# A change to a kernel

A Trainium2 kernel in raw Bass. Each change is traced through the code before it is run; then its result is given, and at the end why.

## The inputs

From the reference program:

~~~python
kernel_name = 'mk_flamingo_gated_d1_seqx_r8_35eb1a'
~~~

The reference program's inputs, by name, type and shape:

~~~text
x: float32 [32, 128, 128]
ctx_1024: float32 [32, 128, 128]
g_xattn: float32 [1]
g_ffn: float32 [1]
L0_ffn_in_proj_w: float32 [384, 128]
L0_ffn_in_proj_b: float32 [384]
L0_ffn_out_proj_w: float32 [128, 128]
L0_ffn_out_proj_b: float32 [128]
L0_ffn_gate_w: float32 [8, 128]
L0_ffn_gate_b: float32 [8]
L0_ffn_expert_w: float32 [8, 128, 128]
L0_ffn_expert_b: float32 [8, 128]
L0_ffn_ln1_w: float32 [128]
L0_ffn_ln1_b: float32 [128]
L0_ffn_ln2_w: float32 [128]
L0_ffn_ln2_b: float32 [128]
~~~

## The kernel

This version passes the check below. Parts that the changes do not touch are left out, as marked.

~~~python
from contextlib import ExitStack
import numpy as np
import concourse.bass as bass
from concourse import mybir
ALU = mybir.AluOpType
ACT = mybir.ActivationFunctionType
AX_X = mybir.AxisListType.X
F32 = mybir.dt.float32
BF16 = mybir.dt.bfloat16
P = 128
B = 32
H = 16
D = P // H
HS = H // 2
NE = 8
HALF = NE // 2
G = 2
W = G * P
GROUPS = B // G
TILES = G * 4
HEADS = 4
RING = 4
PARTS = 3
SLOTS = 7
Q_PART = (0, 1, 0, 1, 0, 1, 2)
K_PART = (0, 1, 2, 0, 1, 2, 0)
STACK = SLOTS + 1
LAG = 13
AV_LAG = LAG + 2
U_COPY = AV_LAG + 4
U_TURN = U_COPY + 1
U_NORM = U_COPY + 2
U_ADD = U_COPY + 3
UNITS = 2 * GROUPS
SEQS = UNITS * G
LAST_TILE = UNITS * TILES
FIRST_SLOT = -3 * TILES
END_SLOT = LAST_TILE + AV_LAG + 8
AHEAD = 4
LATER = 24
LATE_STEP = 12
SCALE = float(D) ** -0.5
EPS = 1e-5
MASKED = -1e30
def gated_block_kernel(nc, x, ctx_in, g_x, g_f, wq_t, wk_t, wv_t, wo_t, bq, bk, bv, bo,
# ... lines 46 to 48 left out
    with es:
        def sb(name, shape, dt=F32):
            return es.enter_context(nc.sbuf_tensor(name, shape, dt))
        def sem(name):
            return es.enter_context(nc.semaphore(name))
# ... lines 54 to 64 left out
        l1wc = sb("l1wc", [P, 1]); l1bc = sb("l1bc", [P, 1])
        cost = sb("cost", [P, P]); sint = sb("sint", [P, P])
        gates = sb("gates_in", [P, 2]); tg = sb("tg", [P, 2])
        mhalf = sb("mhalf", [P, G])
        x_all = sb("x_all", [P, B, P]); c_all = sb("c_all", [P, B, P])
        xn2_all = sb("xn2_all", [P, B, P]); att_all = c_all
        qk = [sb(f"qk{i}", [P, HS, 2, W], BF16) for i in range(RING)]
        krow = sb("krow", [P, W], BF16)
        qrow = [sb(f"qrow{i}", [P, W], BF16) for i in range(2)]
        vaug = [sb(f"vaug{i}", [P, G, H, 48]) for i in range(RING)]
        stats = [sb(f"stats{i}", [P, G, 6]) for i in range(2)]; mv = [sb(f"mv{i}", [P, G, 2]) for i in range(2)]
        ve = [sb(f"ve{i}", [P, G]) for i in range(2)]; rstd = [sb(f"rstd{i}", [P, G]) for i in range(2)]
        xp = [sb(f"xp{i}", [P, G, P]) for i in range(2)]; cp = [sb(f"cp{i}", [P, G, P]) for i in range(2)]
        rc = sb("rc", [P, G, P]); rs = sb("rs", [P, G, P]); xr = sb("xr", [P, G, P])
        txr = sb("txr", [P, 2 * W])
        r32 = sb("r32", [P, 2 * W])
        part = [sb(f"part{i}", [P, 2 * PARTS, W], BF16) for i in range(2)]
        nm = [sb(f"nm{i}", [P, H]) for i in range(2)]
        mr = [sb(f"mr{i}", [P, H]) for i in range(2)]
        mst = [[sb(f"mst{y}{i}", [P, P], BF16) for i in range(2)] for y in range(2)]
        mts = [sb(f"mts{i}", [P, P], BF16) for i in range(2)]
        pt = [sb(f"pt{i}", [P, HEADS, P]) for i in range(4)]
        us = [sb(f"us{i}", [P, W]) for i in range(2)]
        rec = [sb(f"rec{i}", [P, H]) for i in range(2)]; ao = [sb(f"ao{i}", [P, P]) for i in range(2)]
        def ps(name, shape, dt=F32):
            return es.enter_context(nc.psum_tensor(name, shape, dt))
        s_bank = [ps(f"s_bank{i}", [P, 512]) for i in range(2)]
        st_bank = [ps(f"st_bank{i}", [P, 512]) for i in range(2)]
        u_bank = [ps(f"u_bank{i}", [P, 512]) for i in range(2)]
        t_bank = ps("t_bank", [P, 512])
        m_bank = ps("m_bank", [P, 512])
        m_bank_b = m_bank[:, :].bitcast(BF16)
        c_idf = sem("identity_loaded"); c_idb = sem("small_identity_loaded"); c_gates = sem("gates_loaded")
        c_tanh = sem("tanh_ready"); c_half = sem("exponent_set"); c_two = sem("two_best_set")
        c_mst = sem("max_stacks_set"); c_low = [sem(f"lower_set{i}") for i in range(RING)]; c_val = [sem(f"value_columns_set{i}") for i in range(RING)]
        c_late = sem("later_constants_loaded"); c_l2 = sem("last_norm_gated"); c_w = sem("weights_permuted")
        c_zero = sem("rows_zeroed"); c_mz = sem("max_stacks_zeroed"); c_rows = sem("constant_rows_set"); c_krow = sem("constant_rows_stacked")
        x_in = [sem(f"x_loaded{i}") for i in range(AHEAD)]
        stat = sem("stats"); rstd_s = sem("rstd_steps"); ln = sem("ln_applied"); ln2 = sem("ln_second_applied"); perm = sem("context_permuted")
        rope = sem("rope_steps"); vx = sem("x_values"); vy = sem("y_values")
        tr = sem("transposed"); txr_s = sem("y_inputs_t_copied"); proj = sem("y_qk_projected")
        vproj = sem("y_v_projected"); h0_s = sem("high_parts"); r_s = sem("rests_of_high")
        h1_s = sem("middle_parts"); h2_s = sem("low_parts")
        stk = [sem(f"stacks_written{i}") for i in range(RING)]; sc = sem("scores"); mx = sem("maxima")
        ms = sem("max_split_steps"); mt = sem("max_transposed"); mts_s = sem("max_t_copied")
        mrow = [sem(f"max_rows_written{b}") for b in range(2)]
        st = sem("scores_t"); ex = sem("exponentials"); av_s = sem("av")
        ucopy = sem("u_copied"); ut = sem("u_transposed"); rec_s = sem("reciprocal"); norm = sem("normalised")
        res = sem("x_residual_added"); biased = sem("attention_bias_added")
        def in_x(u):
            return 0 <= u < GROUPS
        def in_y(u):
            return GROUPS <= u < UNITS
        def is_seq(q):
            return 0 <= q < SEQS
        def seq_at(n, delay):
            q, r = divmod(n - delay, 4)
            return q if r == 0 and is_seq(q) else None
        def pair(t, u):
            g = u % GROUPS
            return t[:, g * G:(g + 1) * G, :]
        def one(t, q):
            return t[:, q % B, :]
        def stacked(u):
            return 16 * STACK * (u // RING + 1)
        def high_parts(u):
            return u + 1 if u < GROUPS else 2 * (u + 1) - GROUPS
        def rows_done(u):
            return (u + 1) * G if u < GROUPS else GROUPS * G + u - GROUPS + 1
        def row(sp, dst, src, semaphore):
            n = src.shape[0]
            sp.dma_start(dst, src.rearrange("(o n) -> o n", o=1).broadcast_to([dst.shape[0], n])
                         ).then_inc(semaphore, 16)
        def value_columns(engine, i):
            engine.memset(vaug[i][:, :, :, :], 0.0).then_inc(c_low[i], 1)
            engine.wait_ge(c_low[i], 1)
            engine.memset(vaug[i][:, :, :, 16 + D:17 + D], 1.0).then_inc(c_val[i], 1)
        def load_one(queue, u, dst, src):
            queue.dma_start(pair(dst, u), pair(src.rearrange("b s d -> s b d"), u)).then_inc(x_in[u % AHEAD], 16)
        def load_inputs(sp, u):
            if u >= AHEAD:
                sp.wait_ge(x_in[u % AHEAD], 32 * (u // AHEAD))
            load_one(sp, u, x_all, x)
            load_one(sp, u, c_all, ctx_in)
        def later_constants(sp, first, end):
# ... lines 150 to 170 left out
        def stack_parts(queue, u, last_part):
            i = u % RING
            for slot in range(SLOTS):
                rq, rk = Q_PART[slot], K_PART[slot]
                if max(rq, rk) == last_part:
                    queue.dma_start(qk[i][slot:P:8, :, :, :],
                                    part[u % 2][:, rq:PARTS + rk + 1:PARTS + rk - rq, :]).then_inc(stk[i], 16)
        def sp_attention(sp):
            for s in range(FIRST_SLOT // TILES, UNITS):
                u = s + 2
                if 0 <= u < UNITS:
# ... lines 182 to 189 left out
                    sp.wait_ge(h2_s, u + 1)
                    stack_parts(sp, u, 2)
                if AHEAD <= s + 7 < GROUPS:
                    load_inputs(sp, s + 7)
                if 0 <= s <= 8:
                    later_constants(sp, 2 * s, 2 * s + 2)
                elif 9 <= s <= 10:
                    later_constants(sp, 3 * s - 9, 3 * s - 6)
        def pool_attention(pool):
            def deviation(u):
                pool.wait_ge(stat, (u + 1) * 4)
                if u >= 2:
                    pool.wait_ge(ln, rows_done(u - 2))
                by = 1.0 / SCALE ** 2 if in_x(u) else 1.0
                pool.tensor_scalar(ve[u % 2][:, :], mv[u % 2][:, :, 1], by, EPS * by,
                                   ALU.mult, ALU.add).then_inc(rstd_s, 1)
                pool.wait_ge(rstd_s, u * 2 + 1)
                pool.tensor_tensor(rstd[u % 2][:, :], ve[u % 2][:, :], mhalf[:, :], ALU.pow).then_inc(rstd_s, 1)
            def second_row(u):
                pool.wait_ge(rstd_s, u * 2 + 2)
                pool.tensor_scalar(one(xn2_all, u * G + 1), one(x_all, u * G + 1), mv[u % 2][:, 1, 0:1],
                                   rstd[u % 2][:, 1:2], ALU.subtract, ALU.mult).then_inc(ln2, 1)
            def permute_context(u):
                pool.wait_ge(x_in[u % AHEAD], 32 * (u // AHEAD + 1))
                if u >= 2:
                    pool.wait_ge(tr, u - 1)
                pool.tensor_copy(cp[u % 2][:, :, :].rearrange("k b (x hs) -> k b x hs", hs=HS),
                                 pair(c_all, u).rearrange("k b (hs x) -> k b x hs", hs=HS)).then_inc(perm, 1)
            def rotate(u, step):
                k = (u - GROUPS) * 4
                pairs = pair(xn2_all, u).rearrange("q b (i e) -> q b i e", e=2)
                rot = rs[:, :, :].rearrange("q b (i e) -> q b i e", e=2)
                sg = sint[:, :].rearrange("q (i e) -> q i e", e=2)
                if step == 0:
                    pool.wait_ge(ln, rows_done(u))
                    pool.wait_ge(ln2, u - GROUPS + 1)
                    pool.wait_ge(rope, k)
                    pool.tensor_tensor(rc[:, :, :], pair(xn2_all, u), cost[:, :].unsqueeze(1).broadcast_to([P, G, P]),
                                       ALU.mult).then_inc(rope, 1)
                elif step <= 2:
                    e = step - 1
                    pool.tensor_tensor(rot[:, :, :, e], pairs[:, :, :, 1 - e],
                                       sg[:, :, e].unsqueeze(1).broadcast_to([P, G, P // 2]),
                                       ALU.mult).then_inc(rope, 1)
                else:
                    pool.wait_ge(rope, k + 3)
                    pool.wait_ge(tr, u)
                    pool.tensor_tensor(xr[:, :, :], rc[:, :, :], rs[:, :, :], ALU.add).then_inc(rope, 1)
            def add_attention_bias(u):
                pool.wait_ge(tr, u + 1)
                pool.tensor_tensor(pair(xn2_all, u), pair(xn2_all, u), bob[:, :].unsqueeze(1).broadcast_to([P, G, P]),
                                   ALU.add).then_inc(biased, 1)
            def middle_part(u):
                pool.wait_ge(r_s, high_parts(u))
                pool.tensor_scalar(part[u % 2][:, 1:2 * PARTS:PARTS, :], r32[:, :].rearrange("c (o t) -> c o t", o=2), 1.0, 0.0,
                                   ALU.mult, ALU.add).then_inc(h1_s, 1)
            def low_part(u):
                pool.wait_ge(h1_s, u + 1)
                pool.tensor_tensor(part[u % 2][:, 2:2 * PARTS:PARTS, :], r32[:, :].rearrange("c (o t) -> c o t", o=2),
                                   part[u % 2][:, 1:2 * PARTS:PARTS, :], ALU.subtract).then_inc(h2_s, 1)
            def max_split(q):
                b = q % 2
                to = mst[q >= B][b][:, :].rearrange("q (half p hs) -> q half p hs", half=2, hs=HS)
                whole = nm[b][:, :].rearrange("q (half hs) -> q half hs", half=2)
                rest = mr[b][:, :].rearrange("q (half hs) -> q half hs", half=2)
                pool.wait_ge(mx, 4 * q + 4)
                if q >= 2:
                    pool.wait_ge(mt, q - 1)
                pool.tensor_scalar(to[:, :, 0, :], whole, 1.0, 0.0, ALU.mult, ALU.add).then_inc(ms, 1)
                pool.wait_ge(ms, 4 * q + 1)
                pool.tensor_tensor(rest, whole, to[:, :, 0, :], ALU.subtract).then_inc(ms, 1)
                pool.wait_ge(ms, 4 * q + 2)
                pool.tensor_scalar(to[:, :, 1, :], rest, 1.0, 0.0, ALU.mult, ALU.add).then_inc(ms, 1)
                pool.wait_ge(ms, 4 * q + 3)
                pool.tensor_tensor(to[:, :, 2, :], rest, to[:, :, 1, :], ALU.subtract).then_inc(ms, 1)
            def add_residual(q):
                pool.wait_ge(norm, q + 1)
                pool.tensor_tensor(one(x_all, q), one(x_all, q), ao[q % 2][:, :], ALU.add).then_inc(res, 1)
            for n in range(FIRST_SLOT, END_SLOT):
                s, t = divmod(n, TILES)
# ... lines 270 to 300 left out
        def pe_attention(pe):
            def transpose_inputs(u):
                if in_x(u):
                    pe.wait_ge(ln, (u + 1) * G)
                    pe.wait_ge(perm, u + 1)
                    srcs = [xp[u % 2][:, 0, :], xp[u % 2][:, 1, :], cp[u % 2][:, 0, :], cp[u % 2][:, 1, :]]
                else:
                    pe.wait_ge(rope, (u - GROUPS + 1) * 4)
                    srcs = [xr[:, 0, :], xr[:, 1, :], one(xn2_all, u * G), one(xn2_all, u * G + 1)]
                if u > GROUPS:
                    pe.wait_ge(vy, u - GROUPS)
                elif u >= 1:
                    pe.wait_ge(r_s, high_parts(u - 1))
                for i, a in enumerate(srcs):
                    ins = pe.transpose(t_bank[:, i * P:(i + 1) * P], a, idf[:, :])
                ins.then_inc(tr, 1)
            def project(u):
                pe.wait_ge(txr_s, u - GROUPS + 1)
                pe.matmul(t_bank[:, 0:W], wqp[:, :], txr[:, 0:W], start=True, stop=True)
                pe.matmul(t_bank[:, W:2 * W], wkp[:, :], txr[:, 0:W], start=True, stop=True).then_inc(proj, 1)
            def project_v(u):
                pe.wait_ge(r_s, high_parts(u))
                for b in range(G):
                    ins = pe.matmul(t_bank[:, b * P:(b + 1) * P], txr[:, (G + b) * P:(G + b + 1) * P], wv[:, :],
                                    start=True, stop=True)
                ins.then_inc(vproj, 1)
            def triangle(bank, mask, block, half):
                rows = slice(64 * half, 64 * half + 64)
                outs = slice(64 * block, 64 * block + 64)
                to = bank[outs, :].rearrange("p (j k) -> p j k", j=HEADS)[:, :, outs]
                pe.matmul(to, idb[rows, rows], mask[rows, rows].unsqueeze(1).broadcast_to([64, HEADS, 64]),
                          start=True, stop=False, skip_group_check=True)
# ... lines 333 to 375 left out
            def av(m):
# ... lines 377 to 379 left out
                if t == 0:
                    if in_y(u):
                        pe.wait_ge(vy, u - GROUPS + 1)
                    else:
                        pe.wait_ge(vx, u + 1)
# ... lines 385 to 392 left out
            def transpose_max(q):
                pe.wait_ge(ms, 4 * q + 4)
                if q >= 1:
                    pe.wait_ge(mts_s, q)
                pe.transpose(m_bank_b[:, 0:P], mst[q >= B][q % 2][:, :], idb[:, :]).then_inc(mt, 1)
            def transpose_u(q):
                pe.wait_ge(ucopy, q + 1)
                for r in range(2):
                    ins = pe.transpose(u_bank[q % 2][:, W + r * P:W + (r + 1) * P], us[q % 2][:, r * P:(r + 1) * P],
                                       idf[:, :])
                ins.then_inc(ut, 1)
            for n in range(FIRST_SLOT, END_SLOT):
# ... lines 405 to 421 left out
                if q is not None:
                    transpose_u(q)
                if in_x(s + 2) and t == 1:
                    transpose_inputs(s + 2)
                if in_y(s + 2):
# ... lines 427 to 432 left out
        def act_attention(act):
            def high_part(u):
                if in_x(u):
                    act.wait_ge(tr, u + 1)
                else:
                    act.wait_ge(proj, u - GROUPS + 1)
                if u >= 2:
                    act.wait_ge(stk[(u - 2) % RING], stacked(u - 2))
                if in_x(u):
                    act.activation(part[u % 2][:, 0:2 * PARTS:PARTS, :],
                                   t_bank[:, :].rearrange("c (o t) -> c o t", o=2), ACT.Copy).then_inc(h0_s, 1)
                else:
                    for o, bias in enumerate((bqsc, bks)):
                        act.activation(part[u % 2][:, PARTS * o, :], t_bank[:, o * W:(o + 1) * W], ACT.Identity,
                                       bias=bias[:, :]).then_inc(h0_s, 1)
            def copy_inputs_t(u):
                act.wait_ge(tr, u + 1)
                if u > GROUPS:
                    act.wait_ge(vproj, u - GROUPS)
                act.activation(txr[:, :], t_bank[:, :], ACT.Copy).then_inc(txr_s, 1)
            def values(u):
                act.wait_ge(x_in[u % AHEAD], 32 * (u // AHEAD + 1))
                if u >= RING:
                    act.wait_ge(av_s, (u - RING + 1) * TILES)
                else:
                    act.wait_ge(c_val[u], 1)
                act.activation(vaug[u % RING][:, :, :, 16:16 + D],
                               pair(c_all, u).rearrange("k b (h d) -> k b h d", d=D), ACT.Copy).then_inc(vx, 1)
            def exp(m):
                act.wait_ge(st, m + 1)
                if m >= 4:
                    act.wait_ge(av_s, m - 3)
                act.activation(pt[m % 4][:, :, :].rearrange("k j q -> k (j q)"), st_bank[m % 2][:, :],
                               ACT.Exp).then_inc(ex, 1)
            def copy_max(q):
                act.wait_ge(mt, q + 1)
                if q >= 2:
                    act.wait_ge(mrow[q % 2], 16 * (q // 2))
                act.activation(mts[q % 2][:, :], m_bank_b[:, 0:P], ACT.Copy).then_inc(mts_s, 1)
                act.wait_ge(mts_s, q + 1)
                act.dma_start(qk[(q // G) % RING][SLOTS:P:8, :, 0, (q % G) * P:(q % G + 1) * P],
                              mts[q % 2][:, :]).then_inc(mrow[q % 2], 16)
            def copy_u(q):
                act.wait_ge(av_s, 4 * q + 4)
                if q >= 2:
                    act.wait_ge(ut, q - 1)
                act.activation(us[q % 2][:, :], u_bank[q % 2][:, 0:W], ACT.Copy).then_inc(ucopy, 1)
            for n in range(FIRST_SLOT, END_SLOT):
                s, t = divmod(n, TILES)
                if s == LATE_STEP and t == TILES - 1:
                    act.wait_ge(c_late, 16 * LATER)
                    for dst, src, by in ((wqp, wq, SCALE), (wkp, wk, 1.0)):
                        act.activation(dst[:, :].rearrange("i (half d hs) -> i half d hs", half=2, hs=HS),
                                       src[:, :].rearrange("i (d hs half) -> i half d hs", half=2, hs=HS),
                                       ACT.Copy, scale=by).then_inc(c_w, 1)
                    act.activation(bqsc[:, :], bqs[:, :], ACT.Copy, scale=SCALE).then_inc(c_w, 1)
                    act.wait_ge(c_w, 3)
                q = seq_at(n, 6)
                if q is not None:
                    copy_max(q)
                if 0 <= n - LAG < LAST_TILE:
                    exp(n - LAG)
                q = seq_at(n, U_COPY)
                if q is not None:
                    copy_u(q)
                if in_x(s) and t == 4:
                    values(s)
                if in_x(s + 2) and t == 2:
                    high_part(s + 2)
                if s + 2 == 0 and t == 4:
                    act.wait_ge(h1_s, 1)
                    stack_parts(act, 0, 1)
                if in_y(s + 2):
                    if t == 1:
                        copy_inputs_t(s + 2)
                    if t == 3:
                        high_part(s + 2)
        def dve_attention(dve):
            def statistics(u):
                if in_x(u):
                    dve.wait_ge(x_in[u % AHEAD], 32 * (u // AHEAD + 1))
                else:
                    dve.wait_ge(res, (u - GROUPS + 1) * G)
                if u >= 2:
                    dve.wait_ge(ln, rows_done(u - 2))
                if in_y(u - 2):
                    dve.wait_ge(ln2, u - 2 - GROUPS + 1)
                for b in range(G):
                    dve.bn_stats(stats[u % 2][:, b, :], one(x_all, u * G + b)).then_inc(stat, 1)
                dve.wait_ge(stat, u * 4 + 2)
                for b in range(G):
                    dve.bn_aggr(mv[u % 2][:, b, :], stats[u % 2][:, b, :]).then_inc(stat, 1)
            def normalised(u):
                dve.wait_ge(rstd_s, u * 2 + 2)
                if u >= 2:
                    dve.wait_ge(tr, u - 1)
                for b in range(G):
                    dve.tensor_scalar(xp[u % 2][:, b, :].rearrange("q (x hs) -> q x hs", hs=HS),
                                      one(x_all, u * G + b).rearrange("q (hs x) -> q x hs", hs=HS),
                                      mv[u % 2][:, b, 0:1], rstd[u % 2][:, b:b + 1],
                                      ALU.subtract, ALU.mult).then_inc(ln, 1)
            def first_row(u):
                dve.wait_ge(rstd_s, u * 2 + 2)
                dve.tensor_scalar(one(xn2_all, u * G), one(x_all, u * G), mv[u % 2][:, 0, 0:1],
                                  rstd[u % 2][:, 0:1], ALU.subtract, ALU.mult).then_inc(ln, 1)
            def rest_of_high(u):
                dve.wait_ge(h0_s, high_parts(u))
                if u >= 1:
                    dve.wait_ge(h2_s, u)
                if in_x(u):
                    dve.tensor_tensor(r32[:, :].rearrange("c (o t) -> c o t", o=2),
                                      t_bank[:, :].rearrange("c (o t) -> c o t", o=2),
                                      part[u % 2][:, 0:2 * PARTS:PARTS, :], ALU.subtract).then_inc(r_s, 1)
                else:
                    for o, bias in enumerate((bqsc, bks)):
                        dve.scalar_tensor_tensor(out=r32[:, o * W:(o + 1) * W], in0=t_bank[:, o * W:(o + 1) * W],
                                                 scalar=bias[:, 0:1], in1=part[u % 2][:, PARTS * o, :],
                                                 op0=ALU.add, op1=ALU.subtract).then_inc(r_s, 1)
            def values(u):
                dve.wait_ge(vproj, u - GROUPS + 1)
                dve.wait_ge(av_s, (u - RING + 1) * TILES)
                dve.tensor_tensor(vaug[u % RING][:, :, :, 16:16 + D],
                                  t_bank[:, 0:W].rearrange("k (b h d) -> k b h d", b=G, d=D),
                                  bvb[:, :].rearrange("k (h d) -> k h d", d=D).unsqueeze(1)
                                  .broadcast_to([P, G, H, D]), ALU.add).then_inc(vy, 1)
            def maxima(n):
                q, t = divmod(n, 4)
                r, half = t // 2, t % 2
                dve.wait_ge(sc, n + 1)
                if t == 0 and q >= 2:
                    dve.wait_ge(ms, 4 * (q - 2) + 4)
                first = HS * half + HEADS * r
                dve.tensor_reduce(nm[q % 2][:, first:first + HEADS],
                                  s_bank[n % 2][:, :].rearrange("q (j k) -> q j k", j=HEADS),
                                  AX_X, ALU.max, negate=True).then_inc(mx, 1)
            def normalise(q):
                b = q % 2
                view = u_bank[b][:, W:2 * W].rearrange("q (h w) -> q h w", w=16)
                dve.wait_ge(ut, q + 1)
                dve.reciprocal(rec[b][:, :], view[:, :, D]).then_inc(rec_s, 1)
                dve.wait_ge(rec_s, q + 1)
                rb = rec[b][:, :].unsqueeze(2).broadcast_to([P, H, D])
                if q >= B:
                    dve.tensor_tensor(one(att_all, q).rearrange("q (h d) -> q h d", d=D),
                                      view[:, :, 0:D], rb, ALU.mult).then_inc(norm, 1)
                else:
                    if q >= 2:
                        dve.wait_ge(res, q - 1)
                    dve.scalar_tensor_tensor(out=ao[b][:, :].rearrange("q (h d) -> q h d", d=D),
                                             in0=view[:, :, 0:D], scalar=tg[:, 0:1], in1=rb,
                                             op0=ALU.mult, op1=ALU.mult).then_inc(norm, 1)
            for n in range(FIRST_SLOT, END_SLOT):
                s, t = divmod(n, TILES)
                if n == TILES:
                    dve.wait_ge(c_tanh, 1)
                if s == LATE_STEP + 2 and t == 0:
                    dve.wait_ge(c_late, 16 * LATER)
                    dve.wait_ge(c_w, 3)
                if 0 <= n < LAST_TILE:
                    maxima(n)
                q = seq_at(n, U_NORM)
                if q is not None:
                    normalise(q)
                if in_x(s + 2):
                    if t == 0:
                        normalised(s + 2)
                    if t == 3:
                        rest_of_high(s + 2)
                if in_x(s + 3) and t == 4:
                    statistics(s + 3)
                if n == FIRST_SLOT + 5:
                    value_columns(dve, 0)
                if n == FIRST_SLOT + TILES + 2:
                    value_columns(dve, 1)
                if n == FIRST_SLOT + 2 * TILES + 2:
                    value_columns(dve, 2)
                if in_y(s + 4) and t == 5:
                    statistics(s + 4)
                if in_y(s + 3) and t == 1:
                    first_row(s + 3)
                if in_y(s + 2):
# ... lines 614 to 617 left out
        def rstd_of(pool, v_in, v_eps, r_out, semaphore, k):
            pool.tensor_scalar(v_eps, v_in, 1.0, EPS, ALU.mult, ALU.add).then_inc(semaphore, 1)
            pool.wait_ge(semaphore, k + 1)
            pool.tensor_tensor(r_out, v_eps, mhalf[:, :], ALU.pow).then_inc(semaphore, 1)
        def two(name, shape):
            return [sb(f"{name}{i}", shape) for i in range(2)]
        zat = two("z_att", [P, G, P])
        zo_t = two("z_att_t", [P, W])
# ... lines 626 to 647 left out
        GATE = 11
        ACC = G * HALF
        ALL = 1 + 2 * G
        FIN = 3
        def z_steps(body):
            for s in range(-1, GROUPS + 5):
                body(s, s)
        def in_z(c, lag):
            return 0 <= c - lag < GROUPS
        def zpair(t, g):
            return t[:, g * G:(g + 1) * G, :]
        def z_sp(sp):
            def body(s, c):
                if in_z(c, 4):
                    sp.wait_ge(z_fin, (s - 3) * FIN)
                    if c > 4:
                        sp.wait_ge(z_out, (s - 4) * 16)
                    sp.dma_start(out.rearrange("b s d -> s b d")[:, (s - 4) * G:(s - 3) * G, :],
                                 zo[(c - 4) % 2][:, :, :]).then_inc(z_out, 16)
            z_steps(body)
            sp.wait_ge(z_out, 16 * GROUPS)
        def z_pe(pe):
            def transpose_att(g, gc):
                i = gc % 2
                pe.wait_ge(z_at, g + 1)
                if gc >= 2:
                    pe.wait_ge(z_x1c, g - 1)
                for b in range(G):
                    ins = pe.transpose(t_bank[:, b * P:(b + 1) * P], zat[i][:, b, :], idf[:, :])
                ins.then_inc(z_ot, 1)
            def project(g, gc):
                i = gc % 2
                pe.wait_ge(z_otc, g + 1)
                if gc >= 1:
                    pe.wait_ge(z_h, (g - 1) * H1 + 1)
                for b in range(G):
                    dst = m_bank[:, b * P:(b + 1) * P]
                    ins = pe.matmul(dst, zo_t[i][:, b * P:(b + 1) * P], wo[:, :], start=True, stop=True)
                ins.then_inc(z_proj, 1)
            def transpose_n(g, gc):
                i = gc % 2
                pe.wait_ge(z_n, (g + 1) * G)
                for b in range(G):
                    ins = pe.transpose(t_bank[:, b * P:(b + 1) * P], zn[i][:, b, :], idf[:, :])
                ins.then_inc(z_nt, 1)
            def logits(g, gc):
                i = gc % 2
                pe.wait_ge(z_x1c, g + 1)
                if gc >= 1:
                    pe.wait_ge(z_gate, (g - 1) * GATE + 1)
                for b in range(G):
                    ins = pe.matmul(u_bank[1][:, b * NE:(b + 1) * NE], zx1t[i][:, b * P:(b + 1) * P], gwt[:, :],
                                    start=True, stop=True)
                ins.then_inc(z_lg, 1)
            def experts(g, gc, k):
                i = gc % 2
                if gc >= 1:
                    if k == 0:
                        pe.wait_ge(z_acc, g * ACC)
                    else:
                        pe.wait_ge(z_yg, g)
                for b in range(G):
                    ins = pe.matmul(e_bank[b][k][:, :], zx1t[i][:, b * P:(b + 1) * P],
                                    ewt[:, k * 512:(k + 1) * 512], start=True, stop=True)
                ins.then_inc(z_y[k], 1)
            def gates_t(g, gc):
                i = gc % 2
                pe.wait_ge(z_gate, (g + 1) * GATE)
                if gc >= 1:
                    pe.wait_ge(z_all, (g - 1) * ALL + 1)
                for b in range(G):
                    ins = pe.transpose(u_bank[0][0:NE, W + b * P:W + (b + 1) * P], zg[i][:, b, :], idf[:, :])
                ins.then_inc(z_gt, 1)
            def gated_sum(g, gc):
                i = gc % 2
                pe.wait_ge(z_gtc, g + 1)
                pe.wait_ge(z_yg, g + 1)
                for b in range(G):
                    dst = u_bank[0][:, b * P:(b + 1) * P]
                    pe.matmul(dst, zgt[i][:, b * P:(b + 1) * P], ebs[:, :], start=True, stop=False)
                    for e in range(HALF):
                        ins = pe.matmul(dst, idf[:, :], zyg[:, b, e, :], start=False, stop=e == HALF - 1)
                ins.then_inc(z_yb, 1)
# ... lines 731 to 747 left out
        def z_act(act):
            def fetch(g, gc):
                i = gc % 2
                if gc >= 2:
                    act.wait_ge(z_ot, g - 1)
                act.activation(zat[i][:, :, :], zpair(att_all, g), ACT.Copy).then_inc(z_at, 1)
            def copy_att(g, gc):
                i = gc % 2
                act.wait_ge(z_ot, g + 1)
                if gc >= 2:
                    act.wait_ge(z_proj, g - 1)
                act.activation(zo_t[i][:, :], t_bank[:, 0:W], ACT.Copy).then_inc(z_otc, 1)
            def copy_x1(g, gc):
                i = gc % 2
                act.wait_ge(z_nt, g + 1)
                if gc >= 2:
                    act.wait_ge(z_y[1], g - 1)
                act.activation(zx1t[i][:, :], t_bank[:, 0:W], ACT.Identity, bias=l1bc[:, :],
                               scale=l1wc[:, :]).then_inc(z_x1c, 1)
            def gates_exp(g, gc):
                act.wait_ge(z_gate, g * GATE + 2)
                for b in range(G):
                    ins = act.activation(zp[:, b, :], zl[:, b, :], ACT.Exp, bias=zm[:, b:b + 1])
                ins.then_inc(z_exp, 1)
            def copy_gates(g, gc):
                i = gc % 2
                act.wait_ge(z_gt, g + 1)
                if gc >= 2:
                    act.wait_ge(z_yb, g - 1)
                act.activation(zgt[i][:, :], u_bank[0][0:NE, W:2 * W], ACT.Copy).then_inc(z_gtc, 1)
            def gate_experts(g, gc):
                i = gc % 2
                act.wait_ge(z_gate, (g + 1) * GATE)
                act.wait_ge(z_y[1], g + 1)
                if gc >= 1:
                    act.wait_ge(z_yb, g)
                for b in range(G):
                    for e in range(HALF):
                        ins = act.activation(zyg[:, b, e, :], e_bank[b][1][:, e * P:(e + 1) * P], ACT.Copy,
                                             scale=zg[i][:, b, HALF + e:HALF + e + 1])
                ins.then_inc(z_yg, 1)
            def body(s, c):
                if in_z(c, 2):
                    gates_exp(s - 2, c - 2)
                if in_z(c, 0):
                    copy_att(s, c)
                if in_z(c, 1):
                    copy_x1(s - 1, c - 1)
                if in_z(c, -1):
                    fetch(s + 1, c + 1)
                if in_z(c, 2):
                    gate_experts(s - 2, c - 2)
                    copy_gates(s - 2, c - 2)
            z_steps(body)
        def z_dve(dve):
            def attention_sum(g, gc):
                i = gc % 2
                dve.wait_ge(z_proj, g + 1)
                dve.tensor_tensor(zh[i][:, :, :], m_bank[:, 0:W].rearrange("q (b d) -> q b d", b=G),
                                  zpair(xn2_all, g), ALU.add).then_inc(z_h, 1)
                dve.wait_ge(z_h, g * H1 + 1)
                for b in range(G):
                    dve.bn_stats(zst[i][:, b, :], zh[i][:, b, :]).then_inc(z_h, 1)
                dve.wait_ge(z_h, g * H1 + 1 + G)
                for b in range(G):
                    dve.bn_aggr(zmv[i][:, b, :], zst[i][:, b, :]).then_inc(z_h, 1)
            def normalise1(g, gc):
                i = gc % 2
                dve.wait_ge(z_rs, (g + 1) * 2)
                if gc >= 2:
                    dve.wait_ge(z_nt, g - 1)
                    dve.wait_ge(z_x1, (g - 2) * 2 + 1)
                for b in range(G):
                    dve.tensor_scalar(zn[i][:, b, :], zh[i][:, b, :], zmv[i][:, b, 0:1], zrs[i][:, b:b + 1],
                                      ALU.subtract, ALU.mult).then_inc(z_n, 1)
            per_seq = [P, G, NE]
            def shift_logits(g, gc):
                k = g * GATE
                dve.wait_ge(z_lg, g + 1)
                dve.tensor_tensor(zl[:, :, :], u_bank[1][:, 0:G * NE].rearrange("q (b e) -> q b e", b=G),
                                  gbb[:, :].unsqueeze(1).broadcast_to(per_seq), ALU.add).then_inc(z_gate, 1)
                dve.wait_ge(z_gate, k + 1)
                dve.tensor_reduce(zm[:, :], zl[:, :, :], AX_X, ALU.max, negate=True).then_inc(z_gate, 1)
            def gating(g, gc):
# ... lines 832 to 844 left out
                dve.wait_ge(z_gate, k + 9)
                dve.tensor_tensor(zt[:, :, :], zp[:, :, :], zq[:, :, :], ALU.subtract).then_inc(z_gate, 1)
                dve.wait_ge(z_gate, k + 10)
                dve.tensor_tensor(zg[i][:, :, :], zt[:, :, :], zr[:, :].unsqueeze(2).broadcast_to(per_seq),
                                  ALU.mult).then_inc(z_gate, 1)
            def experts(g, gc):
                i = gc % 2
# ... lines 852 to 857 left out
                for e in range(HALF):
                    for b in range(G):
                        if e >= 1:
                            dve.wait_ge(z_acc, k + (e - 1) * G + b + 1)
                        dve.scalar_tensor_tensor(
                            out=zacc[i][e % 2][:, b, :], in0=e_bank[b][0][:, e * P:(e + 1) * P],
                            scalar=zg[i][:, b, e:e + 1], in1=zacc[i][(e + 1) % 2][:, b, :] if e else zx1[i][:, b, :],
                            op0=ALU.mult, op1=ALU.add).then_inc(z_acc, 1)
            def all_experts(g, gc):
                k = g * ALL
# ... lines 868 to 879 left out
            def normalise2(g, gc):
                dve.wait_ge(z_rs2, (g + 1) * 2)
                if gc >= 1:
                    dve.wait_ge(z_fin, (g - 1) * FIN + 1)
                for b in range(G):
                    dve.tensor_scalar(zy[:, b, :], zsum[:, b, :], zmv2[:, b, 0:1], zrs2[:, b:b + 1],
                                      ALU.subtract, ALU.mult).then_inc(z_y2s, 1)
            def body(s, c):
                if in_z(c, 2):
# ... lines 889 to 901 left out
        def z_pool(pool):
            def x1(g, gc):
                i = gc % 2
                pool.wait_ge(z_n, (g + 1) * G)
                pool.tensor_tensor(zw[:, :, :], zn[i][:, :, :], l1w[:, :].unsqueeze(1).broadcast_to([P, G, P]),
                                   ALU.mult).then_inc(z_x1, 1)
                pool.wait_ge(z_x1, g * 2 + 1)
                if gc >= 2:
                    pool.wait_ge(z_acc, (g - 2) * ACC + G)
                pool.tensor_tensor(zx1[i][:, :, :], zw[:, :, :], l1b[:, :].unsqueeze(1).broadcast_to([P, G, P]),
                                   ALU.add).then_inc(z_x1, 1)
            def final(g, gc):
# ... lines 914 to 916 left out
                pool.tensor_tensor(zyw[:, :, :], zy[:, :, :], l2w[:, :].unsqueeze(1).broadcast_to([P, G, P]),
                                   ALU.mult).then_inc(z_fin, 1)
                pool.wait_ge(z_fin, k + 1)
                pool.tensor_tensor(zyb[:, :, :], zyw[:, :, :], l2b[:, :].unsqueeze(1).broadcast_to([P, G, P]),
                                   ALU.add).then_inc(z_fin, 1)
                pool.wait_ge(z_fin, k + 2)
                if gc >= 2:
                    pool.wait_ge(z_out, (g - 1) * 16)
                pool.tensor_tensor(zo[i][:, :, :], zyb[:, :, :], zpair(x_all, g), ALU.add).then_inc(z_fin, 1)
            def factor1(g, gc):
                i = gc % 2
                pool.wait_ge(z_h, (g + 1) * H1)
                if gc >= 2:
                    pool.wait_ge(z_n, (g - 1) * G)
                rstd_of(pool, zmv[i][:, :, 1], zve[i][:, :], zrs[i][:, :], z_rs, g * 2)
            def factor2(g, gc):
                pool.wait_ge(z_all, (g + 1) * ALL)
                rstd_of(pool, zmv2[:, :, 1], zve2[:, :], zrs2[:, :], z_rs2, g * 2)
            def body(s, c):
                if in_z(c, 4):
                    final(s - 4, c - 4)
                if in_z(c, 1):
                    x1(s - 1, c - 1)
                if in_z(c, 0):
                    factor1(s, c)
                if in_z(c, 3):
                    factor2(s - 3, c - 3)
            z_steps(body)
        e_bank = [[s_bank[0], s_bank[1]], [st_bank[0], st_bank[1]]]
        ROW_ZEROS = 3
        ROW_SETS = 10
        block = es.enter_context(nc.Block())
        @block.sync
        def _(sp):
            load_one(sp, 0, x_all, x)
            sp.dma_start(idf[:, :], ident).then_inc(c_idf, 16)
            load_one(sp, 1, x_all, x)
            sp.dma_start(idb[:, :], identb).then_inc(c_idb, 16)
            sp.wait_ge(c_rows, ROW_SETS)
            for i in range(RING):
                sp.dma_start(qk[i][SLOTS:P:8, :, 1, :], krow[:, :]).then_inc(c_krow, 16)
            for u in range(2, AHEAD):
                load_inputs(sp, u)
            sp_attention(sp)
            z_sp(sp)
        @block.gpsimd
        def _(pool):
# ... lines 964 to 973 left out
            for t in (l2w, l2b):
                pool.tensor_scalar(t[:, :], t[:, :], tg[:, 1:2], 0.0, ALU.mult, ALU.add).then_inc(c_l2, 1)
            pool.wait_ge(c_l2, 2)
            z_pool(pool)
        @block.tensor
        def _(pe):
            pe.wait_ge(c_idf, 16)
            pe_attention(pe)
            pe.wait_ge(norm, SEQS)
            pe.wait_ge(mts_s, SEQS)
            z_pe(pe)
        @block.scalar
        def _(act):
            load_one(act, 0, c_all, ctx_in)
            for k, g in enumerate((g_x, g_f)):
                row(act, gates[:, k:k + 1], g, c_gates)
            load_one(act, 1, c_all, ctx_in)
            act.wait_ge(c_gates, 32)
            act.activation(tg[:, :], gates[:, :], ACT.Tanh).then_inc(c_tanh, 1)
            act_attention(act)
            act.wait_ge(norm, SEQS)
            z_act(act)
        @block.vector
        def _(dve):
# ... lines 998 to 1007 left out
            dve_attention(dve)
            dve.wait_ge(biased, GROUPS)
            dve.wait_ge(c_two, 1)
            z_dve(dve)
def kernel(**inputs):
# ... lines 1013 to 1017 left out
    def rows_dh(w):
        return w.reshape((H, D) + w.shape[1:]).swapaxes(0, 1).reshape(w.shape)
    inv_freq = (1.0 / np.float32(10000.0) ** (np.arange(0, D, 2, dtype=np.float32) / np.float32(D))).astype(np.float32)
    angle = np.arange(P, dtype=np.float32)[:, None] * inv_freq[None, :]
    cos_t = np.tile(np.repeat(np.cos(angle), 2, axis=1), (1, H)).astype(np.float32)
    sign = np.tile(np.array([-1.0, 1.0], np.float32), D // 2)
    sin_t = np.tile(np.repeat(np.sin(angle), 2, axis=1) * sign, (1, H)).astype(np.float32)
# ... lines 1025 to 1039 left out
    for name, value in arrays.items():
        value = np.ascontiguousarray(value)
        feed[name] = value
        aps.append(nc.dram_tensor(name, value.shape, mybir.dt.from_np(value.dtype), kind="ExternalInput").ap())
    aps.append(nc.dram_tensor("out", (B, P, P), F32, kind="ExternalOutput").ap())
# ... lines 1045 to 1047 left out
~~~

## The check

Each version is built for the chip and then run in the instruction-level simulator with its race detector on. The run must end, and the outputs must be finite and agree with the reference within bounds. A version can fail by a data race, a semaphore race, a deadlock, NaN or inf, wrong values, a read of memory that it has not written, or a refusal by the build. The simulator fills memory that was never written with NaN and refuses most reads of bytes that still belong to an earlier tile.

## Change 1, to the kernel above

~~~diff
--- before.py
+++ after.py
@@ -74,6 +74,7 @@
         vaug = [sb(f"vaug{i}", [P, G, H, 48]) for i in range(RING)]
         stats = [sb(f"stats{i}", [P, G, 6]) for i in range(2)]; mv = [sb(f"mv{i}", [P, G, 2]) for i in range(2)]
         ve = [sb(f"ve{i}", [P, G]) for i in range(2)]; rstd = [sb(f"rstd{i}", [P, G]) for i in range(2)]
+        offset = [sb(f"offset{i}", [P, G]) for i in range(2)]
         xp = [sb(f"xp{i}", [P, G, P]) for i in range(2)]; cp = [sb(f"cp{i}", [P, G, P]) for i in range(2)]
         rc = sb("rc", [P, G, P]); rs = sb("rs", [P, G, P]); xr = sb("xr", [P, G, P])
         txr = sb("txr", [P, 2 * W])
@@ -100,7 +101,7 @@
         c_late = sem("later_constants_loaded"); c_l2 = sem("last_norm_gated"); c_w = sem("weights_permuted")
         c_zero = sem("rows_zeroed"); c_mz = sem("max_stacks_zeroed"); c_rows = sem("constant_rows_set"); c_krow = sem("constant_rows_stacked")
         x_in = [sem(f"x_loaded{i}") for i in range(AHEAD)]
-        stat = sem("stats"); rstd_s = sem("rstd_steps"); ln = sem("ln_applied"); ln2 = sem("ln_second_applied"); perm = sem("context_permuted")
+        stat = sem("stats"); rstd_s = sem("rstd_steps"); off_s = sem("offsets"); ln = sem("ln_applied"); ln2 = sem("ln_second_applied"); perm = sem("context_permuted")
         rope = sem("rope_steps"); vx = sem("x_values"); vy = sem("y_values")
         tr = sem("transposed"); txr_s = sem("y_inputs_t_copied"); proj = sem("y_qk_projected")
         vproj = sem("y_v_projected"); h0_s = sem("high_parts"); r_s = sem("rests_of_high")
@@ -205,6 +206,11 @@
                                    ALU.mult, ALU.add).then_inc(rstd_s, 1)
                 pool.wait_ge(rstd_s, u * 2 + 1)
                 pool.tensor_tensor(rstd[u % 2][:, :], ve[u % 2][:, :], mhalf[:, :], ALU.pow).then_inc(rstd_s, 1)
+                if in_x(u):
+                    pool.wait_ge(rstd_s, u * 2 + 2)
+                    for b in range(G):
+                        pool.tensor_scalar(offset[u % 2][:, b:b + 1], mv[u % 2][:, b, 0:1], rstd[u % 2][:, b:b + 1], -1.0,
+                                           ALU.mult, ALU.mult).then_inc(off_s, 1)
             def second_row(u):
                 pool.wait_ge(rstd_s, u * 2 + 2)
                 pool.tensor_scalar(one(xn2_all, u * G + 1), one(x_all, u * G + 1), mv[u % 2][:, 1, 0:1],
@@ -445,6 +451,15 @@
                     for o, bias in enumerate((bqsc, bks)):
                         act.activation(part[u % 2][:, PARTS * o, :], t_bank[:, o * W:(o + 1) * W], ACT.Identity,
                                        bias=bias[:, :]).then_inc(h0_s, 1)
+            def normalised(u):
+                act.wait_ge(off_s, (u + 1) * G)
+                if u >= 2:
+                    act.wait_ge(tr, u - 1)
+                for b in range(G):
+                    act.activation(xp[u % 2][:, b, :].rearrange("q (x hs) -> q x hs", hs=HS),
+                                   one(x_all, u * G + b).rearrange("q (hs x) -> q x hs", hs=HS),
+                                   ACT.Identity, bias=offset[u % 2][:, b:b + 1],
+                                   scale=rstd[u % 2][:, b:b + 1]).then_inc(ln, 1)
             def copy_inputs_t(u):
                 act.wait_ge(tr, u + 1)
                 if u > GROUPS:
@@ -495,6 +510,8 @@
                 q = seq_at(n, U_COPY)
                 if q is not None:
                     copy_u(q)
+                if in_x(s + 2) and t == 0:
+                    normalised(s + 2)
                 if in_x(s) and t == 4:
                     values(s)
                 if in_x(s + 2) and t == 2:
@@ -522,15 +539,6 @@
                 dve.wait_ge(stat, u * 4 + 2)
                 for b in range(G):
                     dve.bn_aggr(mv[u % 2][:, b, :], stats[u % 2][:, b, :]).then_inc(stat, 1)
-            def normalised(u):
-                dve.wait_ge(rstd_s, u * 2 + 2)
-                if u >= 2:
-                    dve.wait_ge(tr, u - 1)
-                for b in range(G):
-                    dve.tensor_scalar(xp[u % 2][:, b, :].rearrange("q (x hs) -> q x hs", hs=HS),
-                                      one(x_all, u * G + b).rearrange("q (hs x) -> q x hs", hs=HS),
-                                      mv[u % 2][:, b, 0:1], rstd[u % 2][:, b:b + 1],
-                                      ALU.subtract, ALU.mult).then_inc(ln, 1)
             def first_row(u):
                 dve.wait_ge(rstd_s, u * 2 + 2)
                 dve.tensor_scalar(one(xn2_all, u * G), one(x_all, u * G), mv[u % 2][:, 0, 0:1],
@@ -594,8 +602,6 @@
                 if q is not None:
                     normalise(q)
                 if in_x(s + 2):
-                    if t == 0:
-                        normalised(s + 2)
                     if t == 3:
                         rest_of_high(s + 2)
                 if in_x(s + 3) and t == 4:
~~~

### Trace

**1. The hunks in order.**
- Hunk 1 adds `offset0/1`, `[P, G]` F32, 8 bytes per partition each.
- Hunk 2 adds semaphore `off_s`.
- Hunk 3, in Pool's `deviation(u)` for X units: waits `rstd_s`, then writes two `offset[u % 2]` columns from `mv` and `rstd`, incrementing `off_s` twice.
- Hunk 4 adds an ACT `normalised(u)`: reads `x_all`, `offset`, `rstd`, writes `xp[u % 2]`, increments `ln` twice.
- Hunk 5 calls it on ACT at `in_x(s + 2) and t == 0`, after `copy_max`, `exp`, `copy_u`.
- Hunks 6 and 7 remove the DVE `normalised` and its call. DVE's `first_row` stays and still increments `ln`.

**2. Constants.** G = 2, TILES = 8, GROUPS = 16, UNITS = 32. X units are 0 to 15, Y units 16 to 31. `rows_done(14)` = 30, `rows_done(15)` = 32, `rows_done(16)` = 33.

**3. Is the arithmetic the same?** Before, (x − mean)·r. Now Identity(r·x + offset) with offset = mean·r·(−1.0). The ScalarE formula is func(scale·in + bias), so the value agrees up to rounding. For X units r includes the factor SCALE through `by`, and offset uses the same r. The value holds.

**4. Are the operands legal?** The Pool instruction has a `[P, 1]` fp32 pointer and an immediate, all in SBUF. The ACT instruction has `[P, 1]` fp32 bias and scale, the form that `copy_x1` also uses, and the Trainium skill's ScalarE page allows per-partition pointers for both. The views of `xp` and `x_all` are those of the removed DVE instruction: 128 elements, `[P, 16, 8]`. Nothing there is refused.

**5. Is `offset` written before it is read?** For u = 0, Pool waits `rstd_s >= 2` before reading `rstd`, writes both columns, and `off_s` reaches 2. ACT waits `off_s >= (0 + 1) * 2` = 2. For u = 7 the wait is 16, for u = 15 it is 32. `off_s` has one incrementing engine. Closed by `act.wait_ge(off_s, (u + 1) * G)`.

**6. Which waits left with the DVE block?** `rstd_s >= u*2+2` is now implied, since Pool waits it before the offsets. `tr >= u - 1` moved along. The x load is reached through `statistics` → `stat` → Pool → `off_s`. PE reads `xp` after `ln >= (u + 1) * G`.

**7. Reuse of `mv`, `rstd` and `offset` among X units.** `statistics(u)` waits `ln >= rows_done(u - 2)`; for u = 2 that is 2, both ACT instructions of unit 0. Those came after `off_s` = 2, hence after Pool's reads of `mv[0]`. Pool's `deviation(2)` waits `ln >= 2` before writing `ve`, `rstd` and `offset`. While only ACT increments `ln` this is exact.

**8. A cycle of waits?** For u = 0 ACT is at s = −2, t = 0 and waits only for Pool's offsets, whose `deviation(0)` waits only for `stat` = 4. In the steady state at n = 104 ACT waits `st >= 92` for `exp(91)` and then `off_s`. PE's `transpose_inputs(15)` is at n = 105. The printed lines show no loop; the placement of `deviation` and of `scores` is left out.

**9. Who increments `ln` now?** ACT adds 2 for each of X units 0 to 15, 32 in all. DVE's `first_row(u)` adds 1 for each Y unit. Previously a single in-order engine made both. Question: can DVE's first increment come before ACT's last?

DVE calls `first_row(16)` when s + 3 = 16, t = 1: s = 13, n = 105. ACT calls `normalised(15)` when s + 2 = 15, t = 0: n = 104. The engines share no slot counter, so the loop numbers order nothing by themselves.

**10. What does `first_row(16)` wait for?** Its own wait is `rstd_s >= 34`, Pool's `deviation(16)`. That waits `stat >= 68` and `ln >= rows_done(14)` = 30. `statistics(16)` on DVE (s = 12, t = 5) waits `res >= 2` and `ln >= 30`. All these need only unit 14's ACT work. Pool's `deviation(15)` comes earlier and makes `off_s` 32, which permits `normalised(15)` but does not show that it ran.

**11. Does an earlier wait of DVE supply the order?** At n = 105 DVE first runs `maxima(105)`, waiting `sc >= 106`, scores of unit 13. Then `normalise(21)`, because 105 − 21 = 84 = 4·21. It waits `ut >= 22`. PE's `transpose_u(21)` is at n = 104 and waits `ucopy >= 22`, and ACT's `copy_u(21)` is at 84 + 19 = 103. That is one slot before `normalised(15)` on ACT.

`exp(90)` is at ACT slot 103 and `exp(91)` at 104, and both are issued ahead of `normalised(15)`. `copy_max` runs at 102 and 106; the one at 106 belongs to q = 25, n − 6 = 100, and feeds transposed scores of unit 12. The later DVE wait that does need unit 15's input, `rest_of_high(15)`, is at t = 3, after `first_row(16)`. The body of `scores` is left out, but unit 13's scores need unit 13's stacks, not `xp` of unit 15, and PE's printed wait for unit 15 sits in `transpose_inputs(15)`, after the slot's omitted lines. No printed edge orders ACT's last two increments before DVE's first.

**12. Which wait can be met wrongly?** PE's `transpose_inputs(15)` waits `ln >= 32`. ACT is at 30 after unit 14. One schedule: ACT's first row of unit 15 makes 31, DVE's `first_row(16)` makes 32, and PE passes while ACT has yet to write `xp[1][:, 1, :]`. In the intended schedule both increments are ACT's. Different increments can meet the same value.

Pool's `deviation(17)` and DVE's `statistics(17)` (s = 13, t = 5) also wait `rows_done(15)` = 32. By then DVE has added its own 1, so 31 from ACT suffices and `rstd[1]` could be rewritten under ACT's second read. Neither wait names what it means any more.

**13. Could `rows_done(16)` = 33 hide it?** `rotate(16)` waits 33, the sum of both engines' increments, which is complete only with all of them unless `first_row(17)` counts early. That does not repair the waits for 32.

**14. Weighing.** The offset formula, operands and `off_s` close. The fault is at the X to Y handover, where `ln` has two unordered incrementers while three waits use an exact count. The ambiguity exists on any schedule the detector inspects by ordering; a data race on `xp[1]` or `rstd[1]` is its consequence and depends on timing. The forecast is a semaphore race on `ln` near slots 104 to 109.

Verdict before the run: it fails with a semaphore race (chance of passing: 6 in 100).

### Result

The version failed with a semaphore race.

~~~text
SemaphoreRace: DVE (I-11502) increments semaphore 129:ln_applied from 32 to 33 and is not ordered after PE (I-3893)'s wait for it >= 32, which can be met by Activation (I-9637) (incremented it to 31), Activation (I-9638) (incremented it to 32) and also by Activation (I-9637) (incremented it to 31) and this update: on hardware the wait may pass after either.
~~~

## Trying a fix

Steps 9 to 12 found it. PE (I-3893) waits `ln >= 32` for `transpose_inputs(15)`; Activation I-9637 and I-9638 are unit 15's increments; DVE I-11502, from 32 to 33, is `first_row(16)`. DVE needs an edge after both Activation increments, and `first_row` can wait for it.

~~~diff
--- before.py
+++ after.py
@@ -541,4 +541,5 @@
                     dve.bn_aggr(mv[u % 2][:, b, :], stats[u % 2][:, b, :]).then_inc(stat, 1)
             def first_row(u):
+                dve.wait_ge(ln, GROUPS * G)
                 dve.wait_ge(rstd_s, u * 2 + 2)
                 dve.tensor_scalar(one(xn2_all, u * G), one(x_all, u * G), mv[u % 2][:, 0, 0:1],
~~~

All 32 ACT increments now precede DVE's first, so PE's and Pool's waits for 32 keep their meaning, as does `rows_done(16)` = 33. Later calls find the count reached. The new risk is a deadlock: ACT at slot 104 needs offsets, `tr >= 14` and `st >= 92`, none apparently behind DVE's slot 105. Left-out lines or a later fault remain possible, but the chance is high. Chance of passing: 93 in 100.

The patched version passed the check.

The pass confirms the missing edge: the added wait cures the fault and keeps normalisation on ACT. It was not run on a chip. Given up is the overlap of `first_row(16)`, and DVE's work after it, with `normalised(15)`; DVE would wait for ACT anyway at `rest_of_high(15)`. The try's "DVE needs an edge after both Activation increments" names only one side of the rule: an order after PE's wait for 32 would do as well, and was not tried. The forecast's list for slot 104 omits `act.wait_ge(av_s, m - 3)`, 88 for `exp(91)`, and its deadlock argument guessed at left-out lines.

## Why change 1 failed

The rule that decides the case: an increment that a wait did not count is safe when it is ordered after the wait, or after the increments that the wait counted. `first_row(16)` was ordered after neither. The rule is settled from the tools' source, and the message applies it. In the original kernel DVE made both groups of increments in program order.

A chip could be harmed: the Trainium skill's architecture overview says engines run in parallel and synchronise only through semaphores, so PE could read `xp[1][:, 1, :]` before ACT writes it (not run).

The trace in hindsight. The verdict was right. Step 12 decided it, resting on steps 9 to 11. In the second paragraph of step 12 it is true that both waits use 32 and that DVE has added its own 1, but the conclusions drawn from this are false: that 31 from ACT suffices, that `rstd[1]` could be rewritten under ACT's second read, and that neither wait keeps its meaning. Step 14 repeats this where it names a data race on `rstd[1]`, and step 13 where it speaks of unrepaired "waits for 32" in the plural. The exception in step 13, that `first_row(17)` might count early, cannot occur either: that call is at slot 113 on DVE, after `first_row(16)` and `rest_of_high(15)`. `statistics(17)` (slot 109) comes after `rest_of_high(15)` (slot 107) on DVE, which waits `h0_s >= 16`. ACT makes that count in `high_part(15)` (slot 106), after `normalised(15)` (slot 104). Both of ACT's increments for unit 15 therefore come before `statistics(17)`, and `deviation(17)` follows through `stat >= 72`. So 31 from ACT cannot suffice for those two waits, `rstd[1]` is not rewritten under ACT's second read, and only PE's wait for 32 is ambiguous. The result confirms the missing order that step 11 could claim only from printed edges; `scores` and Pool's placement of `deviation` were left out. The patched version supplies that order with one wait in `first_row`. The damage to `xp[1]` was not run.

To carry over. When some increments of a shared counting semaphore move to another engine, list every remaining incrementer. For each wait near the handover, check that an increment which it does not count is ordered after the wait, or after the increments which it counts; either order is enough, and it may run through other waits.
